# Layer-norm statistics of the GNN residual kernel moved from VectorE batch-norm instructions to accumulator sums and ScalarE centred squares

A Trainium2 kernel in raw Bass, reviewed for correctness before it was run.

## The reference

~~~python
import numpy as np
import jax
import jax.numpy as jnp
def _softmax(x, axis=-1):
    return jax.nn.softmax(x, axis=axis)
def _gelu(x):
    return jax.nn.gelu(x, approximate=True)
def _silu(x):
    return jax.nn.silu(x)
def _sigmoid(x):
    return jax.nn.sigmoid(x)
def _layernorm(x, axis=-1, eps=1e-05):
    m = jnp.mean(x, axis=axis, keepdims=True)
    v = jnp.var(x, axis=axis, keepdims=True)
    return (x - m) / jnp.sqrt(v + eps)
def _scatter_add(tgt, idx, src, axis=0):
    return tgt.at[idx].add(src)
def _segment_sum(src, seg, n):
    return jax.ops.segment_sum(src, seg, n)
kernel_name = 'mk_adj_resnorm_d1_adj_r2_788ee5'
def setup_inputs(seed: int=0):
    np.random.seed(seed)
    _w = jnp.asarray
    def _rec_inputs():
        import jax
        import jax.numpy as jnp
        _gk = jax.random.key(seed)
        x = -0.0002422 + 1 * jax.random.normal(jax.random.fold_in(_gk, 1), (32, 256, 512), jnp.float32)
        _a = jax.random.bernoulli(jax.random.fold_in(_gk, 2), 0.0625, (32, 256, 256))
        adj = _a.astype(jnp.int32)
        return (x, adj)
    x, adj = _rec_inputs()
    def _L0_gnn_setup():
        import jax, jax.numpy as jnp
        import numpy as np
        IN_DIM = 512
        OUT_DIM = 512
        BATCH = 128
        NUM_OBJS = 100
        key = jax.random.key(seed)
        k1, k2, k3, k4, k5 = jax.random.split(key, 5)
        stdv = 1.0 / np.sqrt(OUT_DIM)
        feature = jax.random.normal(k1, (BATCH, NUM_OBJS, IN_DIM), dtype=jnp.float32)
        graph = jax.random.randint(k2, (BATCH, NUM_OBJS, NUM_OBJS), 0, 2, dtype=jnp.int32)
        weight = jax.random.uniform(k3, (IN_DIM, OUT_DIM), dtype=jnp.float32, minval=-stdv, maxval=stdv)
        wq = jax.random.uniform(k4, (IN_DIM, OUT_DIM), dtype=jnp.float32, minval=-stdv, maxval=stdv)
        wk = jax.random.uniform(k5, (IN_DIM, OUT_DIM), dtype=jnp.float32, minval=-stdv, maxval=stdv)
        return {'feature': feature, 'graph': graph, 'weight': weight, 'wq': wq, 'wk': wk}
    _L0_gnn_all = _L0_gnn_setup()
    _L0_gnn_in = {k: v for k, v in _L0_gnn_all.items() if k in ('weight', 'wq', 'wk')}
    del _L0_gnn_all
    return {'x': x, 'adj': adj, 'L0_gnn_weight': _L0_gnn_in['weight'], 'L0_gnn_wq': _L0_gnn_in['wq'], 'L0_gnn_wk': _L0_gnn_in['wk']}
def reference(x, adj, L0_gnn_weight, L0_gnn_wq, L0_gnn_wk):
    import jax
    import jax.numpy as jnp
    def _L0_gnn_ref(feature, graph, weight, wq, wk):
        import jax, jax.numpy as jnp
        import numpy as np
        IN_DIM = 512
        OUT_DIM = 512
        BATCH = 128
        NUM_OBJS = 100
        output = jnp.einsum('bni,io->bno', feature, weight)
        q = jnp.einsum('bni,io->bno', feature, wq)
        k = jnp.einsum('bni,io->bno', feature, wk)
        alpha = jnp.einsum('bno,bmo->bnm', q, k)
        alpha = jnp.maximum(alpha, 0.0) * (graph != 0).astype(alpha.dtype)
        alpha = jax.nn.softmax(alpha, axis=1)
        return jnp.einsum('bnm,bmo->bno', alpha, output)
    x = _layernorm(x + _L0_gnn_ref(x, adj, L0_gnn_weight, L0_gnn_wq, L0_gnn_wk), axis=-1)
    return x
_drawn_inputs = setup_inputs
def setup_inputs(seed=0):
    import zlib
    import numpy as np
    out = dict(_drawn_inputs(seed))
    spreads = {}
    factors = {}
    for name, (base, spread) in spreads.items():
        noise = np.random.default_rng([zlib.crc32(name.encode()), seed]).standard_normal(out[name].shape)
        drawn = base * np.exp(spread * noise) if base else spread * noise
        out[name] = jnp.asarray(drawn.astype(out[name].dtype))
    for name, factor in factors.items():
        out[name] = (out[name] * factor).astype(out[name].dtype)
    return out
~~~

## The kernel before

This version passed the check below.

~~~python
from contextlib import ExitStack
import concourse.bass as bass
from concourse import mybir
ALU = mybir.AluOpType
ACT = mybir.ActivationFunctionType
F32 = mybir.dt.float32
F32R = mybir.dt.float32r
I32 = mybir.dt.int32
P = 128
EPS = 1e-5
def gnn_resnorm(nc: bass.Bass, x, x_t, adj_t, w, wq_t, wk_t, out):
    B, N, D = x.shape
    PAIRS = B // 2
    K = D // P
    M = N // P
    R = 2 * M
    assert D == 512 and 2 * N == 512 and PAIRS % 2 == 0 and PAIRS >= 4 and K == R
    x_rows = x.rearrange("(a b) (t q) d -> a q (b t) d", b=2, q=P)
    out_rows = out.rearrange("(a b) (t q) d -> a q (b t) d", b=2, q=P)
    w_rows = w.rearrange("(k q) o -> q k o", q=P)
    wq_rows = wq_t.rearrange("(k q) j -> q k j", q=P)
    wk_rows = wk_t.rearrange("(k q) i -> q k i", q=P)
    with ExitStack() as ctx:
        def sb(name, shape, dt=F32):
            return ctx.enter_context(nc.sbuf_tensor(name, shape, dt))
        def bank(name):
            return ctx.enter_context(nc.psum_tensor(name, [P, 512], F32))
        def sem(name):
            return ctx.enter_context(nc.semaphore(name))
        xt = sb("xt", [P, 2, K, 2 * N])
        xt_hi = sb("xt_hi", [P, 2, K, 2 * N], F32R)
        xt_lo = sb("xt_lo", [P, 2, K, 2 * N], F32R)
        xn = sb("xn", [P, 2, R, D])
        adj = sb("adj", [P, 2, R, N], I32)
        y = sb("y", [P, 2, R, D])
        t_hi = sb("t_hi", [P, K, 2 * N], F32R)
        t_lo = sb("t_lo", [P, K, 2 * N], F32R)
        v_hi = sb("v_hi", [P, R, D], F32R)
        v_lo = sb("v_lo", [P, R, D], F32R)
        neg_scores = sb("neg_scores", [P, R, N])
        expd = sb("expd", [P, R, N])
        p_hi = sb("p_hi", [P, R, N], F32R)
        p_lo = sb("p_lo", [P, R, N], F32R)
        neg_max = sb("neg_max", [P, R])
        exp_sum = sb("exp_sum", [P, R])
        inv_sum = sb("inv_sum", [P, R])
        stats = sb("stats", [P, R, 6])
        mean_var = sb("mean_var", [P, R, 2])
        var_eps = sb("var_eps", [P, R])
        rstd = sb("rstd", [P, R])
        minus_half = sb("minus_half", [P, R])
        g_hi = sb("g_hi", [P, K, D], F32R)
        g_lo = sb("g_lo", [P, K, D], F32R)
        w_hi = sb("w_hi", [P, K, D], F32R)
        w_lo = sb("w_lo", [P, K, D], F32R)
        wk_hi = sb("wk_hi", [P, K, D], F32R)
        wk_lo = sb("wk_lo", [P, K, D], F32R)
        wk_raw = sb("wk_raw", [P, K, D])
        w_raw, wq_raw = y[:, 0], y[:, 1]
        wq_hi, wq_lo = t_hi, t_lo
        t_bank = [bank(f"t_bank{i}") for i in range(2)]
        o_bank = [bank(f"o_bank{i}") for i in range(2)]
        s_bank = [bank(f"s_bank{i}") for i in range(2)]
        v_bank = [bank(f"v_bank{i}") for i in range(2)]
        x0_loaded = [sem(f"x0_loaded{k}") for k in range(K)]
        w_loaded = [sem(f"w_loaded{k}") for k in range(K)]
        wq_loaded, wk_loaded = sem("wq_loaded"), sem("wk_loaded")
        xt_loaded = [sem(f"xt_loaded{s}") for s in range(2)]
        xn_loaded = [sem(f"xn_loaded{s}") for s in range(2)]
        adj_loaded = [sem(f"adj_loaded{s}") for s in range(2)]
        y_stored = [sem(f"y_stored{s}") for s in range(2)]
        w_hi_ready, w_lo_ready = sem("w_hi_ready"), sem("w_lo_ready")
        qk_hi_ready, qk_lo_ready = sem("qk_hi_ready"), sem("qk_lo_ready")
        g_filled, g_hi_ready, g_lo_ready = sem("g_filled"), sem("g_hi_ready"), sem("g_lo_ready")
        xt_hi_ready, xt_lo_ready = sem("xt_hi_ready"), sem("xt_lo_ready")
        t_filled, t_hi_ready, t_lo_ready = sem("t_filled"), sem("t_hi_ready"), sem("t_lo_ready")
        v_filled, v_hi_ready, v_lo_ready = sem("v_filled"), sem("v_hi_ready"), sem("v_lo_ready")
        s_filled, o_filled = sem("s_filled"), sem("o_filled")
        masked, max_ready, exp_ready = sem("masked"), sem("max_ready"), sem("exp_ready")
        inv_ready, p_hi_ready, p_lo_ready = sem("inv_ready"), sem("p_hi_ready"), sem("p_lo_ready")
        added, stats_ready, mean_ready = sem("added"), sem("stats_ready"), sem("mean_ready")
        half_ready, var_ready, rstd_ready, normed = (
            sem("half_ready"), sem("var_ready"), sem("rstd_ready"), sem("normed"))
        def over_pairs(engine, step):
            with engine.Fori(0, PAIRS // 2 - 1) as i:
                step(2 * i + 1, 1, i)
                step(2 * i + 2, 0, i + 1)
        block = ctx.enter_context(nc.Block())
        @block.sync
        def _(sp):
            def load_xt(p, slot):
                sp.dma_start(xt[:, slot], x_t[p].rearrange("q (k n) -> q k n", k=K)).then_inc(xt_loaded[slot], 16)
            def load_adj(p, slot):
                sp.dma_start(adj[:, slot], adj_t[p].rearrange("q (r n) -> q r n", r=R)).then_inc(adj_loaded[slot], 16)
            def load_xn(p, slot):
                sp.dma_start(xn[:, slot], x_rows[p]).then_inc(xn_loaded[slot], 16)
            def store(p, slot):
                sp.wait_ge(normed, R * p + R)
                sp.dma_start(out_rows[p], y[:, slot]).then_inc(y_stored[slot], 16)
            def step(p, slot, turn, more=2):
                if more >= 2:
                    sp.wait_ge(xt_lo_ready, K * p + K)
                    load_xt(p + 2, slot)
                if more >= 1:
                    sp.wait_ge(added, R * p)
                    load_xn(p + 1, 1 - slot)
                if more >= 2:
                    sp.wait_ge(masked, 2 * p + 2)
                    load_adj(p + 2, slot)
                store(p - 1, 1 - slot)
            x0 = x_t[0].rearrange("q (k n) -> q k n", k=K)
            for k in range(K):
                sp.dma_start(xt[:, 0, k], x0[:, k]).then_inc(x0_loaded[k], 16)
                sp.dma_start(w_raw[:, k], w_rows[:, k]).then_inc(w_loaded[k], 16)
            sp.dma_start(wq_raw, wq_rows).then_inc(wq_loaded, 16)
            sp.dma_start(wk_raw[:], wk_rows).then_inc(wk_loaded, 16)
            load_adj(0, 0)
            load_xt(1, 1)
            load_xn(0, 0)
            load_adj(1, 1)
            sp.wait_ge(xt_lo_ready, K)
            load_xt(2, 0)
            load_xn(1, 1)
            sp.wait_ge(masked, 2)
            load_adj(2, 0)
            with sp.Fori(0, PAIRS // 2 - 2) as i:
                step(2 * i + 1, 1, i)
                step(2 * i + 2, 0, i + 1)
            for p in range(PAIRS - 3, PAIRS):
                step(p, p % 2, p // 2, more=PAIRS - 1 - p)
            store(PAIRS - 1, 1)
            for slot in range(2):
                sp.wait_ge(y_stored[slot], 16 * (PAIRS // 2))
        @block.tensor
        def _(pe):
            def product(dst, a, b, chunks, before=None):
                n = 0
                for k in range(chunks):
                    if before:
                        before(k)
                    for left, right in ((0, 0), (0, 1), (1, 0)):
                        last = nc.tensor.matmul(dst, a[left](k), b[right](k), start=(n == 0),
                                                stop=(n == 3 * chunks - 1))
                        n += 1
                return last
            def fill_g():
                for j in range(K):
                    if j >= 2:
                        pe.wait_ge(g_lo_ready, j - 1)
                    a = [lambda k, s=s: s[:, k, j * P:(j + 1) * P] for s in (wq_hi, wq_lo)]
                    b = [lambda k, s=s: s[:, k, :] for s in (wk_hi, wk_lo)]
                    before = (lambda k: pe.wait_ge(qk_lo_ready, 2 * k + 2)) if j == 0 else None
                    product(t_bank[j % 2][:], a, b, K, before).then_inc(g_filled, 1)
            def fill_t(p, slot, first=False):
                if first:
                    pe.wait_ge(g_lo_ready, K)
                pe.wait_ge(xt_lo_ready, K * p + K)
                for i in range(K):
                    if not (first and i < 2):
                        pe.wait_ge(t_lo_ready, K * p + i - 1)
                    a = [lambda k, s=s: s[:, k, i * P:(i + 1) * P] for s in (g_hi, g_lo)]
                    b = [lambda k, s=s: s[:, slot, k, :] for s in (xt_hi, xt_lo)]
                    product(t_bank[i % 2][:], a, b, K).then_inc(t_filled, 1)
            def fill_s(p, slot, first=False):
                pe.wait_ge(t_lo_ready, K * p + K)
                for g in range(2):
                    if not first:
                        pe.wait_ge(masked, 2 * p + g - 1)
                    for m in range(M):
                        at = g * N + m * P
                        a = [lambda k, s=s: s[:, slot, k, at:at + P] for s in (xt_hi, xt_lo)]
                        b = [lambda k, s=s: s[:, k, g * N:(g + 1) * N] for s in (t_hi, t_lo)]
                        last = product(s_bank[g][:, m * N:(m + 1) * N], a, b, K)
                    last.then_inc(s_filled, 1)
            def fill_v(p, slot, first=False):
                for r in range(R):
                    if not (first and r < 2):
                        pe.wait_ge(v_lo_ready, R * p + r - 1)
                    a = [lambda k, s=s: s[:, slot, k, r * P:(r + 1) * P] for s in (xt_hi, xt_lo)]
                    b = [lambda k, s=s: s[:, k, :] for s in (w_hi, w_lo)]
                    def split(k):
                        pe.wait_ge(xt_lo_ready, k + 1)
                        pe.wait_ge(w_lo_ready, k + 1)
                    product(v_bank[r % 2][:], a, b, K, split if first and r == 0 else None).then_inc(v_filled, 1)
            def fill_o(p, first=False):
                pe.wait_ge(v_lo_ready, R * p + R)
                pe.wait_ge(p_lo_ready, R * p + R)
                for r in range(R):
                    g, n = divmod(r, M)
                    if not (first and r < 2):
                        pe.wait_ge(added, R * p + r - 1)
                    a = [lambda m, s=s: s[:, g * M + m, n * P:(n + 1) * P] for s in (p_hi, p_lo)]
                    b = [lambda m, s=s: s[:, g * M + m, :] for s in (v_hi, v_lo)]
                    product(o_bank[r % 2][:], a, b, M).then_inc(o_filled, 1)
            def step(p, slot, turn, first=False):
                fill_t(p, slot)
                fill_o(p - 1, first)
                fill_s(p, slot)
                fill_v(p, slot)
            fill_v(0, 0, first=True)
            fill_g()
            fill_t(0, 0, first=True)
            fill_s(0, 0, first=True)
            step(1, 1, 0, first=True)
            step(2, 0, 1)
            with pe.Fori(1, PAIRS // 2 - 1) as i:
                step(2 * i + 1, 1, i)
                step(2 * i + 2, 0, i + 1)
            step(PAIRS - 1, 1, PAIRS // 2 - 1)
            fill_o(PAIRS - 1)
        @block.scalar
        def _(act):
            def split_x(p, slot, k):
                nc.scalar.copy(xt_hi[:, slot, k], xt[:, slot, k]).then_inc(xt_hi_ready, 1)
            def split_next_x(p, slot, turn, k):
                if k == 0:
                    act.wait_ge(xt_loaded[slot], 16 * turn)
                    act.wait_ge(v_filled, R * p - R)
                split_x(p, slot, k)
            def split_v(p, r):
                act.wait_ge(v_filled, R * p + r + 1)
                nc.scalar.copy(v_hi[:, r], v_bank[r % 2][:]).then_inc(v_hi_ready, 1)
            def split_t(p, i):
                act.wait_ge(t_filled, K * p + i + 1)
                nc.scalar.copy(t_hi[:, i], t_bank[i % 2][:]).then_inc(t_hi_ready, 1)
            def exponent(p, r):
                act.wait_ge(max_ready, R * p + r + 1)
                nc.scalar.activation(expd[:, r], neg_scores[:, r], ACT.Exp, bias=neg_max[:, r:r + 1],
                                     scale=-1.0, accum_out=exp_sum[:, r:r + 1]).then_inc(exp_ready, 1)
            def split_p(p, r):
                if r == 0:
                    act.wait_ge(inv_ready, p + 1)
                nc.scalar.activation(p_hi[:, r], expd[:, r], ACT.Copy,
                                     scale=inv_sum[:, r:r + 1]).then_inc(p_hi_ready, 1)
            def step(p, slot, turn, more=True):
                for i in range(K):
                    split_t(p, i)
                    if more:
                        split_next_x(p + 1, 1 - slot, turn + 1 if slot == 0 else turn + 1, i)
                exponent(p, 0)
                exponent(p, 1)
                split_v(p, 0)
                exponent(p, 2)
                exponent(p, 3)
                split_v(p, 1)
                split_p(p, 0)
                split_p(p, 1)
                split_v(p, 2)
                split_p(p, 2)
                split_p(p, 3)
                split_v(p, 3)
            for k in range(K):
                act.wait_ge(x0_loaded[k], 16)
                split_x(0, 0, k)
                act.wait_ge(w_loaded[k], 16)
                nc.scalar.copy(w_hi[:, k], w_raw[:, k]).then_inc(w_hi_ready, 1)
            act.wait_ge(wq_loaded, 16)
            act.wait_ge(wk_loaded, 16)
            for k in range(K):
                nc.scalar.copy(wq_hi[:, k], wq_raw[:, k]).then_inc(qk_hi_ready, 1)
                nc.scalar.copy(wk_hi[:, k], wk_raw[:, k]).then_inc(qk_hi_ready, 1)
                split_v(0, k)
            for j in range(K):
                act.wait_ge(g_filled, j + 1)
                nc.scalar.mul(g_hi[:, j], t_bank[j % 2][:], -1.0).then_inc(g_hi_ready, 1)
            for i in range(K):
                split_t(0, i)
                if i == 0:
                    act.wait_ge(xt_loaded[1], 16)
                split_x(1, 1, i)
            for r in range(R):
                exponent(0, r)
            for r in range(R):
                split_p(0, r)
            over_pairs(act, step)
            step(PAIRS - 1, 1, PAIRS // 2 - 1, more=False)
        @block.vector
        def _(dve):
            def rest(dst, whole, hi):
                return nc.vector.tensor_tensor(dst, whole, hi.bitcast(F32), ALU.subtract)
            def split_x(p, slot, k):
                dve.wait_ge(xt_hi_ready, K * p + k + 1)
                rest(xt_lo[:, slot, k], xt[:, slot, k], xt_hi[:, slot, k]).then_inc(xt_lo_ready, 1)
            def split_t(p, i):
                dve.wait_ge(t_hi_ready, K * p + i + 1)
                rest(t_lo[:, i], t_bank[i % 2][:], t_hi[:, i]).then_inc(t_lo_ready, 1)
            def split_v(p, r):
                dve.wait_ge(v_hi_ready, R * p + r + 1)
                rest(v_lo[:, r], v_bank[r % 2][:], v_hi[:, r]).then_inc(v_lo_ready, 1)
            def mask(p, slot, turn, g):
                if g == 0:
                    dve.wait_ge(adj_loaded[slot], 16 * turn + 16)
                dve.wait_ge(s_filled, 2 * p + g + 1)
                nc.vector.scalar_tensor_tensor(
                    out=neg_scores[:, g * M:(g + 1) * M], in0=adj[:, slot, g * M:(g + 1) * M], scalar=0.0,
                    in1=s_bank[g][:].rearrange("q (m n) -> q m n", m=M), op0=ALU.not_equal,
                    op1=ALU.mult).then_inc(masked, 1)
            def relu_max(p, r):
                dve.wait_ge(masked, 2 * p + r // M + 1)
                nc.vector.tensor_scalar(neg_scores[:, r], neg_scores[:, r], 0.0, None, ALU.min, ALU.min,
                                        accum_out=neg_max[:, r:r + 1]).then_inc(max_ready, 1)
            def invert(p):
                dve.wait_ge(exp_ready, R * p + R)
                nc.vector.reciprocal(inv_sum[:], exp_sum[:]).then_inc(inv_ready, 1)
            def split_p(p, r):
                if r == 0:
                    dve.wait_ge(inv_ready, p + 1)
                dve.wait_ge(p_hi_ready, R * p + r + 1)
                nc.vector.scalar_tensor_tensor(
                    out=p_lo[:, r], in0=expd[:, r], scalar=inv_sum[:, r:r + 1],
                    in1=p_hi[:, r].bitcast(F32), op0=ALU.mult, op1=ALU.subtract).then_inc(p_lo_ready, 1)
            def residual(p, slot, turn, r):
                if r == 0:
                    dve.wait_ge(xn_loaded[slot], 16 * turn + 16)
                    dve.wait_ge(y_stored[slot], 16 * turn)
                dve.wait_ge(o_filled, R * p + r + 1)
                nc.vector.tensor_tensor(y[:, slot, r], o_bank[r % 2][:], xn[:, slot, r], ALU.add).then_inc(added, 1)
            def statistics(p, slot, r):
                dve.wait_ge(added, R * p + r + 1)
                nc.vector.bn_stats(stats[:, r], y[:, slot, r]).then_inc(stats_ready, 1)
            def variances(p):
                dve.wait_ge(stats_ready, R * p + R)
                for r in range(R):
                    nc.vector.bn_aggr(mean_var[:, r], stats[:, r]).then_inc(mean_ready, 1)
                dve.wait_ge(mean_ready, R * p + R)
                nc.vector.tensor_scalar_add(var_eps[:], mean_var[:, :, 1], EPS).then_inc(var_ready, 1)
            def normalise(p, slot, r):
                if r == 0:
                    dve.wait_ge(rstd_ready, p + 1)
                nc.vector.tensor_scalar(y[:, slot, r], y[:, slot, r], mean_var[:, r, 0:1], rstd[:, r:r + 1],
                                        ALU.subtract, ALU.mult).then_inc(normed, 1)
            def finish(p, slot, turn):
                residual(p, slot, turn, 0)
                for r in range(1, R):
                    residual(p, slot, turn, r)
                    statistics(p, slot, r - 1)
                statistics(p, slot, R - 1)
            def step(p, slot, turn, more=True):
                before = turn if slot == 1 else turn - 1
                for i in range(K):
                    split_t(p, i)
                    if more:
                        split_x(p + 1, 1 - slot, i)
                finish(p - 1, 1 - slot, before)
                mask(p, slot, turn, 0)
                relu_max(p, 0)
                relu_max(p, 1)
                variances(p - 1)
                mask(p, slot, turn, 1)
                relu_max(p, 2)
                relu_max(p, 3)
                split_v(p, 0)
                normalise(p - 1, 1 - slot, 0)
                normalise(p - 1, 1 - slot, 1)
                split_v(p, 1)
                invert(p)
                normalise(p - 1, 1 - slot, 2)
                normalise(p - 1, 1 - slot, 3)
                split_v(p, 2)
                split_p(p, 0)
                split_p(p, 1)
                split_v(p, 3)
                split_p(p, 2)
                split_p(p, 3)
            for k in range(K):
                split_x(0, 0, k)
                dve.wait_ge(w_hi_ready, k + 1)
                rest(w_lo[:, k], w_raw[:, k], w_hi[:, k]).then_inc(w_lo_ready, 1)
            for k in range(K):
                dve.wait_ge(qk_hi_ready, 2 * k + 2)
                rest(wq_lo[:, k], wq_raw[:, k], wq_hi[:, k]).then_inc(qk_lo_ready, 1)
                rest(wk_lo[:, k], wk_raw[:, k], wk_hi[:, k]).then_inc(qk_lo_ready, 1)
                split_v(0, k)
            for j in range(K):
                dve.wait_ge(g_hi_ready, j + 1)
                nc.vector.scalar_tensor_tensor(
                    out=g_lo[:, j], in0=t_bank[j % 2][:], scalar=-1.0, in1=g_hi[:, j].bitcast(F32),
                    op0=ALU.mult, op1=ALU.subtract).then_inc(g_lo_ready, 1)
            for i in range(K):
                split_t(0, i)
                split_x(1, 1, i)
            for g in range(2):
                mask(0, 0, 0, g)
                for r in range(g * M, (g + 1) * M):
                    relu_max(0, r)
            invert(0)
            for r in range(R):
                split_p(0, r)
            over_pairs(dve, step)
            step(PAIRS - 1, 1, PAIRS // 2 - 1, more=False)
            finish(PAIRS - 1, 1, PAIRS // 2 - 1)
            variances(PAIRS - 1)
            for r in range(R):
                normalise(PAIRS - 1, 1, r)
        @block.gpsimd
        def _(pool):
            nc.gpsimd.memset(minus_half[:], -0.5).then_inc(half_ready, 1)
            pool.wait_ge(half_ready, 1)
            with pool.Fori(0, PAIRS) as p:
                pool.wait_ge(var_ready, p + 1)
                nc.gpsimd.tensor_tensor(rstd[:], var_eps[:], minus_half[:], ALU.pow).then_inc(rstd_ready, 1)
def kernel(x, adj, L0_gnn_weight, L0_gnn_wq, L0_gnn_wk):
    import numpy as np
    from concourse import bacc
    from concourse.bass_utils import run_bass_kernel_spmd
    x, adj = np.asarray(x), np.asarray(adj)
    B, N, D = x.shape
    arrays = {
        "x": np.ascontiguousarray(x),
        "x_t": np.ascontiguousarray(
            x.reshape(B // 2, 2, N, D // P, P).transpose(0, 4, 3, 1, 2)).reshape(B // 2, P, -1),
        "adj_t": np.ascontiguousarray(
            adj.reshape(B // 2, 2, N, N // P, P).transpose(0, 4, 1, 3, 2)).reshape(B // 2, P, -1),
        "w": np.ascontiguousarray(L0_gnn_weight),
        "wq_t": np.ascontiguousarray(np.asarray(L0_gnn_wq).T),
        "wk_t": np.ascontiguousarray(np.asarray(L0_gnn_wk).T),
    }
    nc = bacc.Bacc("TRN2", target_bir_lowering=False, num_devices=1)
    args = [nc.dram_tensor(f"in_{name}", a.shape, mybir.dt.from_np(a.dtype), kind="ExternalInput").ap()
            for name, a in arrays.items()]
    out = nc.dram_tensor("out", x.shape, F32, kind="ExternalOutput").ap()
    gnn_resnorm(nc, *args, out)
    r = run_bass_kernel_spmd(nc, [{f"in_{name}": a for name, a in arrays.items()}], core_ids=[0])
    return r.results[0]["out"]
~~~

## The change

The change takes the layer-norm statistics pass off VectorE. The residual add now also yields each row's sum through `accum_out`. VectorE turns that into a negated mean, and ScalarE computes the centred sum of squares with a `Square` activation whose bias is that mean. VectorE then forms variance plus epsilon in one small instruction, and the wait for it sits after all four ReLU/max passes so that ScalarE's work overlaps with masking. The turn argument of `split_next_x` is also simplified.

~~~diff
--- before.py
+++ after.py
@@ -43,10 +43,12 @@
         p_lo = sb("p_lo", [P, R, N], F32R)
         neg_max = sb("neg_max", [P, R])
         exp_sum = sb("exp_sum", [P, R])
         inv_sum = sb("inv_sum", [P, R])
-        stats = sb("stats", [P, R, 6])
-        mean_var = sb("mean_var", [P, R, 2])
+        y_sum = sb("y_sum", [P, R])
+        neg_mean = sb("neg_mean", [P, R])
+        square_sum = sb("square_sum", [P, R])
+        squares = sb("squares", [P, D])
         var_eps = sb("var_eps", [P, R])
         rstd = sb("rstd", [P, R])
         minus_half = sb("minus_half", [P, R])
         g_hi = sb("g_hi", [P, K, D], F32R)
@@ -77,9 +79,9 @@
         v_filled, v_hi_ready, v_lo_ready = sem("v_filled"), sem("v_hi_ready"), sem("v_lo_ready")
         s_filled, o_filled = sem("s_filled"), sem("o_filled")
         masked, max_ready, exp_ready = sem("masked"), sem("max_ready"), sem("exp_ready")
         inv_ready, p_hi_ready, p_lo_ready = sem("inv_ready"), sem("p_hi_ready"), sem("p_lo_ready")
-        added, stats_ready, mean_ready = sem("added"), sem("stats_ready"), sem("mean_ready")
+        added, mean_ready, squared = sem("added"), sem("mean_ready"), sem("squared")
         half_ready, var_ready, rstd_ready, normed = (
             sem("half_ready"), sem("var_ready"), sem("rstd_ready"), sem("normed"))
         def over_pairs(engine, step):
             with engine.Fori(0, PAIRS // 2 - 1) as i:
@@ -213,9 +215,9 @@
             def split_x(p, slot, k):
                 nc.scalar.copy(xt_hi[:, slot, k], xt[:, slot, k]).then_inc(xt_hi_ready, 1)
             def split_next_x(p, slot, turn, k):
                 if k == 0:
-                    act.wait_ge(xt_loaded[slot], 16 * turn)
+                    act.wait_ge(xt_loaded[slot], 16 * turn + 16)
                     act.wait_ge(v_filled, R * p - R)
                 split_x(p, slot, k)
             def split_v(p, r):
                 act.wait_ge(v_filled, R * p + r + 1)
@@ -231,13 +233,20 @@
                 if r == 0:
                     act.wait_ge(inv_ready, p + 1)
                 nc.scalar.activation(p_hi[:, r], expd[:, r], ACT.Copy,
                                      scale=inv_sum[:, r:r + 1]).then_inc(p_hi_ready, 1)
+            def centred_squares(p, slot, r):
+                if r == 0:
+                    act.wait_ge(mean_ready, p + 1)
+                nc.scalar.activation(squares[:], y[:, slot, r], ACT.Square, bias=neg_mean[:, r:r + 1],
+                                     accum_out=square_sum[:, r:r + 1]).then_inc(squared, 1)
             def step(p, slot, turn, more=True):
                 for i in range(K):
                     split_t(p, i)
                     if more:
-                        split_next_x(p + 1, 1 - slot, turn + 1 if slot == 0 else turn + 1, i)
+                        split_next_x(p + 1, 1 - slot, turn, i)
+                for r in range(R):
+                    centred_squares(p - 1, 1 - slot, r)
                 exponent(p, 0)
                 exponent(p, 1)
                 split_v(p, 0)
                 exponent(p, 2)
@@ -273,8 +282,10 @@
             for r in range(R):
                 split_p(0, r)
             over_pairs(act, step)
             step(PAIRS - 1, 1, PAIRS // 2 - 1, more=False)
+            for r in range(R):
+                centred_squares(PAIRS - 1, 1, r)
         @block.vector
         def _(dve):
             def rest(dst, whole, hi):
                 return nc.vector.tensor_tensor(dst, whole, hi.bitcast(F32), ALU.subtract)
@@ -313,29 +324,27 @@
                 if r == 0:
                     dve.wait_ge(xn_loaded[slot], 16 * turn + 16)
                     dve.wait_ge(y_stored[slot], 16 * turn)
                 dve.wait_ge(o_filled, R * p + r + 1)
-                nc.vector.tensor_tensor(y[:, slot, r], o_bank[r % 2][:], xn[:, slot, r], ALU.add).then_inc(added, 1)
-            def statistics(p, slot, r):
-                dve.wait_ge(added, R * p + r + 1)
-                nc.vector.bn_stats(stats[:, r], y[:, slot, r]).then_inc(stats_ready, 1)
+                nc.vector.scalar_tensor_tensor(
+                    out=y[:, slot, r], in0=o_bank[r % 2][:], scalar=1.0, in1=xn[:, slot, r], op0=ALU.mult,
+                    op1=ALU.add, accum_out=y_sum[:, r:r + 1]).then_inc(added, 1)
+            def means(p):
+                dve.wait_ge(added, R * p + R)
+                nc.vector.tensor_scalar_mul(neg_mean[:], y_sum[:], -1.0 / D).then_inc(mean_ready, 1)
             def variances(p):
-                dve.wait_ge(stats_ready, R * p + R)
-                for r in range(R):
-                    nc.vector.bn_aggr(mean_var[:, r], stats[:, r]).then_inc(mean_ready, 1)
-                dve.wait_ge(mean_ready, R * p + R)
-                nc.vector.tensor_scalar_add(var_eps[:], mean_var[:, :, 1], EPS).then_inc(var_ready, 1)
+                dve.wait_ge(squared, R * p + R)
+                nc.vector.tensor_scalar(var_eps[:], square_sum[:], 1.0 / D, EPS, ALU.mult,
+                                        ALU.add).then_inc(var_ready, 1)
             def normalise(p, slot, r):
                 if r == 0:
                     dve.wait_ge(rstd_ready, p + 1)
-                nc.vector.tensor_scalar(y[:, slot, r], y[:, slot, r], mean_var[:, r, 0:1], rstd[:, r:r + 1],
-                                        ALU.subtract, ALU.mult).then_inc(normed, 1)
+                nc.vector.tensor_scalar(y[:, slot, r], y[:, slot, r], neg_mean[:, r:r + 1], rstd[:, r:r + 1],
+                                        ALU.add, ALU.mult).then_inc(normed, 1)
             def finish(p, slot, turn):
-                residual(p, slot, turn, 0)
-                for r in range(1, R):
+                for r in range(R):
                     residual(p, slot, turn, r)
-                    statistics(p, slot, r - 1)
-                statistics(p, slot, R - 1)
+                means(p)
             def step(p, slot, turn, more=True):
                 before = turn if slot == 1 else turn - 1
                 for i in range(K):
                     split_t(p, i)
@@ -344,12 +353,12 @@
                 finish(p - 1, 1 - slot, before)
                 mask(p, slot, turn, 0)
                 relu_max(p, 0)
                 relu_max(p, 1)
-                variances(p - 1)
                 mask(p, slot, turn, 1)
                 relu_max(p, 2)
                 relu_max(p, 3)
+                variances(p - 1)
                 split_v(p, 0)
                 normalise(p - 1, 1 - slot, 0)
                 normalise(p - 1, 1 - slot, 1)
                 split_v(p, 1)
~~~

## The check

The check is the build for the chip, then a run in the instruction-level simulator with its race detector on. The run must end, and the outputs must be finite and agree with the reference within bounds. The ways it can end:

A. it passes
B. a data race: two accesses to the same memory (SBUF, PSUM or DRAM) that nothing orders, a PSUM bank conflict among them
C. a semaphore race: a wait that different increments can meet, or an increment or clear that is not ordered with a wait and can change what the wait sees
D. deadlock or hang: instructions wait on each other for ever, whether the build finds the cycle, the simulator stops, or the run times out
E. NaN or inf turns up in an output or on the way
F. wrong values: finite, but they differ from the reference by more than the check allows
G. a read of memory that was never written or still holds another tile's data, or an access out of bounds
H. the build refuses the kernel: no space, an operand or instruction that the hardware rules do not allow, or a check of the builder such as low-precision accumulation
I. the chip stops the program with an error

## The review, before the run

**`y`.** `residual` writes it on VectorE and `centred_squares` reads it on ScalarE. `means` waits `added, R * p + R`, and ScalarE waits `mean_ready, p + 1`, so all four rows have landed before the read. `normalise` overwrites `y` in place only after `rstd_ready, p + 1`. That follows `var_ready`, which follows `dve.wait_ge(squared, R * p + R)`, so ScalarE has finished reading. The store still waits on `normed`, and reuse of the slot still waits on `y_stored`.

**`y_sum`.** Its same-engine read in `means` is covered by the `added` wait. The next pair's `residual` comes after `variances(p)`. That waits on `squared`, which ScalarE raises only after `mean_ready`, so the read is over.

**`neg_mean`.** ScalarE's reads finish before `variances(p)` passes. `normalise(p)` also reads it on VectorE. `means(p + 1)` is later in that queue, behind `o_filled` waits that depend on VectorE's subsequent `split_v` and `split_p` work.

**`square_sum`.** `variances(p)` reads it after `squared`. ScalarE rewrites it only after `mean_ready, p + 2`, and VectorE raises that after `variances(p)` in its own order.

**`var_eps`, `rstd`.** The handshake with GpSimd is unchanged: one `var_ready` and one `rstd_ready` per pair.

**`squares`.** This place deserves the least trust. Four back-to-back activations write the same `[P, D]` scratch with no wait between them. Nothing reads it, the writer is one engine, and ScalarE is a strict FIFO according to the Trainium skill's TensorE page. The order of dead writes cannot alter a result. Only a detector that counts same-engine write-after-write as unordered would object. Across pairs the `mean_ready` wait orders the writes.

**Counts.** With PAIRS = 16, ScalarE's steps 1 to 15 cover pairs 0 to 14 and the epilogue covers pair 15. `squared` therefore reaches 64, and the last wait is 4·15 + 4 = 64. `mean_ready` reaches 16 and the last wait is 16. Each has a single producing engine.

**`split_next_x`.** In `step(2i+1, 1, i)` the next pair 2i+2 is load i+1 on slot 0, because pair 0 used `x0_loaded`; the wait is 16i + 16. In `step(2i+2, 0, i+1)`, pair 2i+3 is load i+2 on slot 1; the wait is 16(i+1) + 16. Both equal the old values.

**Deadlock.** In step p ScalarE finishes `split_t(p)` and `split_next_x(p + 1)`, then waits on `mean_ready`. VectorE reaches `means(p - 1)` needing those splits and `fill_o(p - 1)`, whose inputs were completed in step p-1. ScalarE then raises `squared` before any `exponent`. VectorE's masks and ReLUs do not need ScalarE between `means` and `variances`. `split_v(p, 0)` follows the exponents, whose `max_ready` counts are already posted. No cycle appears.

**Operands.** `scalar_tensor_tensor` takes one PSUM tensor and one SBUF tensor, which respects the one-PSUM-input rule on the Trainium skill's PSUM page. The new point is `accum_out` on this instruction; `tensor_scalar` and `activation` already use it here. With `op1=ALU.add`, either a fixed sum or reduction by `op1` gives the row sum.

**Space.** The large buffers total about 192 KiB per partition and `squares` adds 2 KiB. That is below the roughly 208 KiB usable on trn2 according to the Trainium skill's SBUF page. One semaphore was added for one removed.

**Numerics.** `neg_mean` is −sum/512. The variance is Σ(y − mean)²/512 in float32, the population variance the reference uses, and centring first avoids cancellation. `normalise` adds `neg_mean`, so the sign is right. `Square` has a tight table budget.

**Uninitialised reads.** Every statistics column is written for all four `r` before use.

Chances: A 0.73, B 0.12, C 0.01, D 0.02, E 0.01, F 0.03, G 0.01, H 0.06, I 0.01.

Forecast: A

## The result

The version failed with a data race.

~~~text
RaceCondition: Single-core race (core 0)
WRITE(squares) without proper synchronization with prior op WRITE(squares) which is Activation instruction #49, but this WRITE is only synchronized with Activation instructions through #48.
Prior Instruction I-1508 : ACT Activation wait:S[mean_ready]>=R[Activation_tmp_1471] out=[dt.float32@squares_set:[[512, 128], [1, 512]], dt.float32@square_sum_set:[[4, 128], [1, 1]]] in=[dt.float32@y_set:[[4096, 128], [1, 512]], dt.float32@neg_mean_set:[[4, 128], [1, 1]], 1, 0] func=ActivationFunctionType.Square  update:S[squared]++1
Current Instruction I-1509 : ACT Activation out=[dt.float32@squares_set:[[512, 128], [1, 512]], dt.float32@square_sum_set+1:[[4, 128], [1, 1]]] in=[dt.float32@y_set+512:[[4096, 128], [1, 512]], dt.float32@neg_mean_set+1:[[4, 128], [1, 1]], 1, 0] func=ActivationFunctionType.Square  update:S[squared]++1
~~~

## The repair

A later version passed the same check. Against the failing version:

~~~diff
--- before.py
+++ after.py
@@ -47,7 +47,7 @@
         y_sum = sb("y_sum", [P, R])
         neg_mean = sb("neg_mean", [P, R])
         square_sum = sb("square_sum", [P, R])
-        squares = sb("squares", [P, D])
+        squares = sb("squares", [P, R, D])
         var_eps = sb("var_eps", [P, R])
         rstd = sb("rstd", [P, R])
         minus_half = sb("minus_half", [P, R])
@@ -237,7 +237,7 @@
             def centred_squares(p, slot, r):
                 if r == 0:
                     act.wait_ge(mean_ready, p + 1)
-                nc.scalar.activation(squares[:], y[:, slot, r], ACT.Square, bias=neg_mean[:, r:r + 1],
+                nc.scalar.activation(squares[:, r], y[:, slot, r], ACT.Square, bias=neg_mean[:, r:r + 1],
                                      accum_out=square_sum[:, r:r + 1]).then_inc(squared, 1)
             def step(p, slot, turn, more=True):
                 for i in range(K):
~~~

## Which parts matter

Each of these was run through the same check:

- only the part of the repair at lines 50 to 50 (from `squares = sb("squares", [P, D])`) of the failing version: was refused by the build ("AssertionError: activation free size mismatch: AP[0] has 2048 elements per partition, AP[1] has 512 elements per partition /   line 284, in _: over_pairs(act, step) /   line 88, in over_pairs: step(2 * i + 1, 1, i)")
- only the part of the repair at lines 240 to 240 (from `nc.scalar.activation(squares[:], y[:, slot, r], ACT.Square, bias=neg_m`) of the failing version: was refused by the build ("AssertionError: activation free size mismatch: AP[0] has 1 elements per partition, AP[1] has 512 elements per partition /   line 284, in _: over_pairs(act, step) /   line 88, in over_pairs: step(2 * i + 1, 1, i)")

## Why

The fault is one scratch tensor shared by four consecutive activations. `squares = sb("squares", [P, D])` holds a single row block. `centred_squares` writes all of it for every `r`: `nc.scalar.activation(squares[:], y[:, slot, r], ACT.Square, ...)`. Only `r == 0` carries a wait, `act.wait_ge(mean_ready, p + 1)`. Between the call for one `r` and the next, ScalarE waits on nothing, so no semaphore wait shows that the earlier write has finished.

The message's numbers can be counted out, taking each `copy`, `mul` and `activation` on ScalarE as one instruction.

- The first prologue loop issues 8 (four of `xt_hi`, four of `w_hi`).
- The second issues 12 (`wq_hi`, `wk_hi` and `split_v`, four times), which makes 20.
- The four `g_hi` multiplies make 24.
- The loop of `split_t(0, i)` and `split_x(1, 1, i)` makes 32.
- Four `exponent` and four `split_p` make 40.
- The first loop step, p = 1, issues four `split_t` and four `split_next_x`, which makes 48.

Number 49 is therefore `centred_squares(0, 0, 0)`, the prior instruction in the message, which carries the `mean_ready` wait. The current instruction is `r = 1`, with `square_sum_set+1` and `y_set+512`.

The limit "through #48" also follows. The last of the 48 increments `xt_hi_ready`. VectorE's `split_x` waits on that count before it runs `finish` and `means`. `means` then increments `mean_ready`, which ScalarE waits for at number 49. That wait proves everything through 48. Nothing afterwards proves 49 before number 50 writes the same 512 columns.

The writes of `r = 2` and `r = 3` have the same form. The tool named only the first conflict.

The repair enlarges the tensor to `[P, R, D]` and writes `squares[:, r]`, so the four writes of one pair no longer overlap. Reuse of a column by the next pair is ordered. `variances(p)` waits `squared, R * p + R`, VectorE runs `means(p + 1)` after it, and ScalarE's `r == 0` call for pair p + 1 waits for that `mean_ready`. Four columns are therefore enough.

This takes the overlap away rather than hiding it. However, no output depended on it, because no instruction reads `squares`. The result that matters is the accumulator column `square_sum[:, r:r + 1]`, which was separate for each `r` already.

Both lines are needed. With the allocation alone, the build refuses because the output has 2048 elements (4 × 512) against 512. With the indexed write alone, `squares[:, r]` of a `[P, D]` tensor is one element against 512.

The changes to `split_next_x`, `residual`, `means`, `variances` and `normalise` stay in the version that passed and have nothing to do with the failure.

Keeping `[P, D]` and adding a wait on `squared` before each later `r` should also order the writes. That is not run, and it would put a wait between activations.

## On a chip

On a chip this overlap should do no harm: `squares` is never read, so the order in which its writes land cannot reach an output. This rests on the code; no chip run is shown.

## The review in hindsight

The review picked out the right place, calling `squares` the one that "deserves the least trust" and noting "Four back-to-back activations write the same `[P, D]` scratch with no wait between them." It then closed the point with "The order of dead writes cannot alter a result." That argues about output values, whereas the race detector reported an unordered write over a write although nothing reads the bytes.

It also leaned on ScalarE being "a strict FIFO" and assumed that queue order counts as ordering. The kernel itself pointed the other way. GpSimd waits on its own memset with `pool.wait_ge(half_ready, 1)`. VectorE waits on its own `added` before `means`, and the older version waited on its own `mean_ready`. The review even credited the `added` wait for a same-engine dependence on `y_sum`, then asked for no such wait on `squares`.

It did write "Only a detector that counts same-engine write-after-write as unordered would object", and it gave B 0.12. Its ordering argument across pairs was right and is what lets four columns suffice. It named the cause but forecast A.

## What to carry to other kernels

When an instruction is added only for its accumulator output, treat its unwanted main output as a real buffer. Back-to-back instructions that write it need separate regions, or a semaphore wait or an explicit drain between them, to pass this check, even on one engine; the `squared` increments alone did not order them. This check reports an unordered write over a write although nothing reads the bytes. After splitting such a scratch, find the wait that orders its reuse on the next loop trip.
